# A change to a kernel

A Trainium2 kernel in raw Bass. Each change is traced through the code before it is run; then its result is given, and at the end why.

## The inputs

From the reference program:

~~~python
kernel_name = 'mk_flamingo_gated_d2_seqx_r8_c5c51d'
~~~

The reference program's inputs, by name, type and shape:

~~~text
x: float32 [128, 64, 128]
ctx_1024: float32 [128, 64, 128]
mask_1x1xSxS2_ik0: int32 [1, 1, 64, 64]
g_xattn: float32 [2]
g_ffn: float32 [2]
L0_xattn_Wq: float32 [128, 128]
L0_xattn_bq: float32 [128]
L0_xattn_Wk: float32 [128, 128]
L0_xattn_bk: float32 [128]
L0_xattn_Wv: float32 [128, 128]
L0_xattn_bv: float32 [128]
L0_xattn_Wo: float32 [128, 128]
L0_xattn_bo: float32 [128]
L0_ffn_gate_w: float32 [128, 4]
L0_ffn_gate_b: float32 [4]
L0_ffn_dp_w1: float32 [128, 64]
L0_ffn_dp_b1: float32 [64]
L0_ffn_dp_w2: float32 [64, 1]
L0_ffn_dp_b2: float32 [1]
L0_ffn_ew1: float32 [4, 128, 256]
L0_ffn_eb1: float32 [4, 256]
L0_ffn_ew2: float32 [4, 256, 128]
L0_ffn_eb2: float32 [4, 128]
L1_xattn_Wq: float32 [128, 128]
L1_xattn_bq: float32 [128]
L1_xattn_Wk: float32 [128, 128]
L1_xattn_bk: float32 [128]
L1_xattn_Wv: float32 [128, 128]
L1_xattn_bv: float32 [128]
L1_xattn_Wo: float32 [128, 128]
L1_xattn_bo: float32 [128]
L1_ffn_w1: float32 [512, 128]
L1_ffn_conv_w: float32 [512, 1, 3]
L1_ffn_conv_b: float32 [512]
L1_ffn_w2: float32 [128, 512]
~~~

## The kernel

This version passes the check below. Parts that the changes do not touch are left out, as marked.

~~~python
import math
import concourse.bass as bass
from concourse import mybir
from contextlib import ExitStack
F32 = mybir.dt.float32
BF16 = mybir.dt.bfloat16
I32 = mybir.dt.int32
ALU = mybir.AluOpType
ACT = mybir.ActivationFunctionType
AX = mybir.AxisListType
P = 128
B, S, D = 128, 64, 128
H, HD = 16, 8
BT = P // S
T = B // BT
NPAIR = H // 2
JH, RQ = 4, 4
E, HE = 4, 256
EC = E * HE // P
DPH = 64
GW = E + DPH
F = 512
FC = F // P
TAPS = 3
VW = HD + 1
LN_EPS = 1e-5
Q_EPS = 1e-5
SCALE = 1.0 / math.sqrt(HD)
NEG = 1e30
ROUND = 1.5 * 2.0 ** 23
C_ID, C_ONE, C_J, C_R, C_H, C_TIE, C_THR, C_POW, C_RND, C_EPS, C_NEG = \
    0, 128, 256, 260, 264, 266, 282, 285, 286, 287, 288
C_ALL = 289
def build(nc, a, out):
    with ExitStack() as ctx:
        def sb(name, shape, dt=F32):
            return ctx.enter_context(nc.sbuf_tensor(name, shape, dt))
        def sem(name):
            return ctx.enter_context(nc.semaphore(name))
        bank = [ctx.enter_context(nc.psum_tensor(f"bank{i}", [P, 512], F32)) for i in range(8)]
        const = sb("const", [P, C_ALL])
# ... lines 42 to 49 left out
        b_col = sb("b_col", [P, 2, 3])
# ... lines 51 to 64 left out
        ew1 = sb("ew1", [P, EC, P])
        eb1 = sb("eb1", [P, EC])
        ew2 = sb("ew2", [P, EC, P])
        eb2 = sb("eb2", [P, E, P])
# ... lines 69 to 82 left out
        xn = sb("xn", [P, 2, D])
# ... lines 84 to 87 left out
        vb = sb("vb", [P, 2, NPAIR, BT, 2, VW])
# ... lines 89 to 91 left out
        rden = sb("rden", [P, H])
        o_n = sb("o_n", [P, 2, P])
        o_t = sb("o_t", [P, P])
        mxt = sb("mxt", [P, 2, P])
        hid = sb("hid", [P, 2, EC, P])
        gl = sb("gl", [P, GW])
# ... lines 98 to 101 left out
        gm = sb("gm", [P, 1])
        ge = sb("ge", [P, E])
# ... lines 104 to 106 left out
        g_ew = sb("g_ew", [P, E])
        g_sum = sb("g_sum", [P, 1])
        g_rs = sb("g_rs", [P, 1])
        gwt = sb("gwt", [P, 2, E])
        eb_t = sb("eb_t", [P, E, P])
        eb_acc = sb("eb_acc", [P, 2, P])
        y_acc = sb("y_acc", [P, 2, P])
# ... lines 114 to 140 left out
        def wait(eng, name, value):
            if isinstance(value, int) and value <= 0:
                return
            eng.wait_ge(s[name], value)
        def run_tiles(eng, step, lead, lag, lo=2):
            n = (T - lead - lo) // 2
            for t in range(-lead, lo):
                step(t, t % 2, lambda k: 0 <= t + k < T)
            with eng.Fori(0, n) as i:
                for par in range(2):
                    step(i * 2 + (lo + par), par, lambda k: True)
            for t in range(lo + 2 * n, T + lag):
                step(t, t % 2, lambda k: 0 <= t + k < T)
        def x_tile(t):
            return x_all[:, bass.ds(t * D, D)]
        def ln_stats(dve, f, t, par):
            n = f * T + t
            if f == 0:
                dve.wait_ge(x_in[par], (t + (2 - par)) * 8)
            else:
                wait(dve, (None, "x_attn", "y_v", "x_attn")[f], (0, t + 1, 4 * t + 4, T + t + 1)[f])
            wait(dve, "ln_mv", n - 1)
            dve.bn_stats(ln_st[:, par, :], x_tile(t)).then_inc(s["ln"], 1)
        def ln_mean_ready(dve, f, t):
            n = f * T + t
            wait(dve, "ln_ready", LN_STEPS * (n - 1))
            wait(dve, "ln", n + 1)
        def ln_mean(dve, par):
            dve.bn_aggr(ln_mv[:, par, :], ln_st[:, par, :]).then_inc(s["ln_mv"], 1)
        LN_STEPS = 4
        def ln_rstd(pool, f, t, par):
            n = f * T + t
            m = LN_STEPS * n
            def step(out, a, b, op):
                pool.tensor_tensor(out, a, b, op).then_inc(s["ln_ready"], 1)
            wait(pool, "ln_mv", n + 1)
            wait(pool, "xn_ready", n - 1)
            step(ln_ve[:, par, :], ln_mv[:, par, 1:2], const[:, C_EPS:C_EPS + 1], ALU.add)
            step(ln_nm[:, par, :], ln_mv[:, par, 0:1], const[:, C_NEG:C_NEG + 1], ALU.mult)
            pool.wait_ge(s["ln_ready"], m + 2)
            step(ln_rs[:, par, :], ln_ve[:, par, :], const[:, C_POW:C_POW + 1], ALU.pow)
            pool.wait_ge(s["ln_ready"], m + 3)
            step(ln_nr[:, par, :], ln_nm[:, par, :], ln_rs[:, par, :], ALU.mult)
        def ln_apply(act, f, t, par, free, free_at):
            n = f * T + t
            wait(act, "ln_ready", LN_STEPS * (n + 1))
            wait(act, free, free_at)
            act.activation(xn[:, par, :], x_tile(t), ACT.Identity, bias=ln_nr[:, par, :],
                           scale=ln_rs[:, par, :]).then_inc(s["xn_ready"], 1)
# ... lines 190 to 192 left out
            def load(dst, src, name):
                sp.dma_start(dst, src).then_inc(s[name], 16)
            def col(v):
                return v.rearrange("(p o) -> p o", o=1)
# ... lines 197 to 210 left out
            def load_ctx(L, t, par):
                wait(sp, "xc_tr", L * T + t - 1)
                sp.dma_start(ctx_in[:, par, :], c_d[bass.ds(t * P, P), :]).then_inc(ctx_ld[par], 16)
            def attention0(t, par, has):
                if has(3):
                    if not isinstance(t, int) or t + 3 >= 2:
                        wait(sp, "ln", t + 2)
                    sp.dma_start(x_all[:, bass.ds((t + 3) * D, D)], x_d[bass.ds((t + 3) * P, P), :])\
                        .then_inc(x_in[1 - par], 16)
                if has(1):
                    load_ctx(0, t + 1, 1 - par)
# ... lines 222 to 238 left out
            def attention1(t, par, has):
                if has(1):
                    load_ctx(1, t + 1, 1 - par)
            run_tiles(sp, attention1, 1, 0)
            def store(t, par, has):
                wait(sp, "x_out", t + 1)
                sp.dma_start(o_d[bass.ds(t * P, P), :], x_tile(t)).then_inc(stored, 16)
            run_tiles(sp, store, 0, 0)
            sp.wait_ge(stored, 16 * T)
        MOE_LOADS = 6 + E * 5
        @block.gpsimd
        def _(pool):
            pool.memset(xtap[:], 0.0).then_inc(s["ones_set"], 1)
            pool.wait_ge(s["const_in"], 16)
            def attention(L):
                def step(t, par, has):
                    if has(3):
                        ln_rstd(pool, 2 * L, t + 3, 1 - par)
                    if has(1):
                        n = L * T + t + 1
                        wait(pool, "xn_ready", 2 * L * T + t + 2)
                        pool.tensor_tensor(x_tile(t + 1), x_tile(t + 1), bo_row[:, L, :], ALU.add)\
                            .then_inc(s["bo_added"], 1)
                return step
            pool.wait_ge(s["setup_v"], 2)
            run_tiles(pool, attention(0), 3, 0)
            def experts(t, par, has):
                if has(3):
                    ln_rstd(pool, 1, t + 3, 1 - par)
                if has(0):
                    wait(pool, "gate_done", t + 1)
                    wait(pool, "eb_added", t)
                    pool.tensor_tensor(eb_t[:, 0, :], eb2[:, 0, :], gwt[:, par, 0:1].to_broadcast([P, P]), ALU.mult)\
                        .then_inc(s["eb_v"], 1)
                    for e in range(1, E):
                        pool.tensor_scalar(eb_t[:, e, :], eb2[:, e, :], gwt[:, par, e:e + 1], 0.0, ALU.mult, ALU.add)\
                            .then_inc(s["eb_v"], 1)
                    pool.wait_ge(s["eb_v"], t * 6 + 4)
                    pool.tensor_tensor(eb_acc[:, :, :], eb_t[:, 0:2, :], eb_t[:, 2:4, :], ALU.add).then_inc(s["eb_v"], 1)
                    pool.wait_ge(s["eb_v"], t * 6 + 5)
                    pool.tensor_tensor(eb_t[:, 0, :], eb_acc[:, 0, :], eb_acc[:, 1, :], ALU.add).then_inc(s["eb_v"], 1)
                    pool.wait_ge(s["eb_v"], t * 6 + 6)
                    wait(pool, "xn_ready", T + t + 1)
                    pool.tensor_tensor(x_tile(t), x_tile(t), eb_t[:, 0, :], ALU.add).then_inc(s["eb_added"], 1)
            run_tiles(pool, experts, 3, 0)
            run_tiles(pool, attention(1), 3, 0)
            def ffn(t, par, has):
                if has(4):
                    ln_rstd(pool, 3, t + 4, par)
            run_tiles(pool, ffn, 4, 0, lo=4)
        @block.scalar
        def _(act):
# ... lines 291 to 298 left out
            def attention(L):
                def step(t, par, has):
                    n = L * T + t
                    o = 1 - par
                    if has(-2):
                        wait(act, "o_tr", n - 1)
                        wait(act, "wo_mm", n - 2)
                        act.activation(o_t[:], bank[7][:, 0:P], ACT.Identity, bias=b_col[:, L, 2:3])\
                            .then_inc(s["o_copied"], 1)
                    if has(1):
                        wait(act, "xc_tr", n + 2)
                        wait(act, "qkv_mm", n)
                        act.activation(xct[:, o, :, :, :, :].rearrange("p a b c k -> p (a b) c k"),
                                       bank[4][:, 0:2 * P].rearrange("p (a k) -> p a k", k=S).unsqueeze(2)
                                       .to_broadcast([P, 2 * BT, 2, S]), ACT.Copy).then_inc(s["xc_copied"], 1)
                    if has(-1):
                        for half in range(2):
                            wait(act, "p_tr", 2 * (n - 1) + half + 1)
                            wait(act, "pv_mm", n - 1)
                            act.activation(prob_t[:, 4 * half:4 * half + 4, :], bank[2 + half][:], ACT.Copy)\
                                .then_inc(s["p_copied"], 1)
                    if has(0):
                        for half in range(2):
                            wait(act, "sub_done", 2 * n + half + 1)
                            v = prob[:, par, half * 512:(half + 1) * 512]
                            act.activation(v, v, ACT.Exp, scale=SCALE).then_inc(s["exp_done"], 1)
                    if has(2):
                        ln_apply(act, 2 * L, t + 2, par, "xc_tr", n + 1)
                return step
            run_tiles(act, attention(0), 3, 2)
            def experts(t, par, has):
                o = 1 - par
                if has(1):
                    wait(act, "mx_tr", t + 2)
                    wait(act, "hid_mm", 2 * t)
                    wait(act, "gate_mm", t)
                    act.activation(mxt[:, o, :], bank[4][:, 0:P], ACT.Copy).then_inc(s["mx_copied"], 1)
                if has(0):
                    wait(act, "gate_v", 12 * t + 3)
                    act.activation(ge[:], gl[:, 0:E], ACT.Exp, bias=gm[:]).then_inc(s["exp_gate"], 1)
                    wait(act, "hid_mm", 2 * t + 2)
                    wait(act, "y_mm", t - 1)
                    for c in range(4, EC):
                        act.activation(hid[:, par, c, :], bank[1][:, (c - 4) * P:(c - 3) * P], ACT.Relu,
                                       bias=eb1[:, c:c + 1]).then_inc(s["hid_a"], 1)
                if has(2):
                    ln_apply(act, 1, t + 2, par, "mx_tr", t + 1)
            act.wait_ge(s["moe_w_in"], 16 * MOE_LOADS)
            run_tiles(act, experts, 3, 0)
            run_tiles(act, attention(1), 3, 2)
# ... lines 349 to 353 left out
            def ffn(t, par, has):
                o = 1 - par
                if has(-2):
                    wait(act, "sc_ready", t + 2)
                    wait(act, "q2_tr", t - 3)
                    act.activation(q2[:, par, :], hact[:, par, :], ACT.Identity, scale=sc_q[:, o, 1:2],
                                   bias=const[:, C_RND:C_RND + 1]).then_inc(s["q2_ready"], 1)
                if has(-1):
                    wait(act, "hpre_done", t)
                    wait(act, "h_max", t - 2)
                    act.activation(hact[:, o, :], hpre[:, o, :], ACT.Silu).then_inc(s["silu_done"], 1)
                if has(1):
                    wait(act, "sc_ready", t + 2)
                    wait(act, "xq_ready", t + 1)
                    act.activation(q1[:], xn[:, o, :], ACT.Identity, scale=sc_q[:, o, 0:1],
                                   bias=const[:, C_RND:C_RND + 1]).then_inc(s["q1_done"], 1)
                if has(3):
                    wait(act, "q1_done", t + 2)
                    ln_apply(act, 3, t + 3, o, "x_max", t + 2)
                if has(1):
                    wait(act, "xq_tr", t + 2)
                    wait(act, "conv_mm", t)
                    src = bank[4][:, 0:P].rearrange("p (b s) -> p b s", b=BT)
                    act.activation(xtap[:, o, 0, :, 1:S], src[:, :, 0:S - 1], ACT.Copy)
                    act.activation(xtap[:, o, 1, :, :], src, ACT.Copy)
                    act.activation(xtap[:, o, 2, :, 0:S - 1], src[:, :, 1:S], ACT.Copy).then_inc(s["xq_copied"], 1)
            run_tiles(act, ffn, 4, 2, lo=4)
        @block.vector
        def _(dve):
# ... lines 383 to 409 left out
            for r in range(RQ):
                dve.tensor_scalar(q_mask[:, 1, r, :].rearrange("p (b s) -> p b s", b=BT),
                                  bank[6][:, 0:S].unsqueeze(1).to_broadcast([P, BT, S]),
                                  const[:, C_R + r:C_R + r + 1], None, ALU.mult).then_inc(s["setup_v"], 1)
            def attention(L):
                def step(t, par, has):
                    n = L * T + t
                    o = 1 - par
                    if has(0):
                        for half in range(2):
                            wait(dve, "scores_mm", 2 * n + half + 1)
                            sc = bank[half][:].rearrange("p (h k) -> p h k", k=S)
                            m = smax[:, half * 8:half * 8 + 8]
                            wait(dve, "sub_done", 2 * n + half - 1)
                            dve.tensor_reduce(m, sc, AX.X, ALU.max).then_inc(s["smax_done"], 1)
                            dve.wait_ge(s["smax_done"], 2 * n + half + 1)
                            wait(dve, "p_tr", 2 * (n - 1))
                            dve.tensor_tensor(prob[:, par, half * 512:(half + 1) * 512].rearrange("p (h k) -> p h k", k=S),
                                              sc, m.unsqueeze(2).to_broadcast([P, 8, S]), ALU.subtract)\
                                .then_inc(s["sub_done"], 1)
                    if has(3):
                        ln_stats(dve, 2 * L, t + 3, o)
                    if has(-2):
                        wait(dve, "wo_mm", n - 1)
                        wait(dve, "bo_added", n - 1)
                        dve.tensor_tensor(x_tile(t - 2), bank[7][:, P:2 * P], x_tile(t - 2), ALU.add)\
                            .then_inc(s["x_attn"], 1)
                    if has(1):
                        wait(dve, "qkv_mm", n + 2)
                        wait(dve, "scores_mm", 2 * n)
                        dve.scalar_tensor_tensor(
# ... lines 441 to 443 left out
                        dve.scalar_tensor_tensor(
                            out=kj[:, o, :, :], in0=bank[5][:, P:2 * P].unsqueeze(1).to_broadcast([P, JH, P]),
                            scalar=b_col[:, L, 1:2],
                            in1=const[:, C_J:C_J + JH].unsqueeze(2).to_broadcast([P, JH, P]),
                            op0=ALU.add, op1=ALU.mult).then_inc(s["qk_ready"], 1)
                    if has(-1):
                        wait(dve, "pv_mm", n)
                        wait(dve, "o_tr", n - 2)
                        ov = bank[6][:, 0:NPAIR * BT * 2 * VW].rearrange("p (i b h v) -> p i b h v", i=NPAIR, b=BT, h=2)
                        rv = rden[:].rearrange("p (i h) -> p i h", h=2)
                        onv = o_n[:, o, :].rearrange("p (i h v) -> p i h v", i=NPAIR, h=2)
                        wait(dve, "o_norm", 2 * (n - 1))
                        for b in range(BT):
                            q = slice(b * S, (b + 1) * S)
                            dve.reciprocal(rv[q], ov[q, :, b, :, HD]).then_inc(s["rden_done"], 1)
                        dve.wait_ge(s["rden_done"], 2 * n)
                        for b in range(BT):
                            q = slice(b * S, (b + 1) * S)
                            dve.tensor_tensor(onv[q], ov[q, :, b, :, 0:HD],
                                              rv[q].unsqueeze(3).to_broadcast([S, NPAIR, 2, HD]), ALU.mult)\
                                .then_inc(s["o_norm"], 1)
                    if has(1):
                        wait(dve, "pv_mm", n)
                    if has(3):
                        ln_mean_ready(dve, 2 * L, t + 3)
                    if has(1):
                        for b in range(BT):
                            dve.tensor_tensor(
                                vb[:, o, :, b, :, 0:HD],
                                bank[5][:, (2 + b) * P:(3 + b) * P].rearrange("p (i h v) -> p i h v", i=NPAIR, h=2),
                                const[:, C_H:C_H + 2].unsqueeze(1).unsqueeze(3).to_broadcast([P, NPAIR, 2, HD]),
                                ALU.mult).then_inc(s["v_ready"], 1)
                    if has(3):
                        ln_mean(dve, o)
                return step
            run_tiles(dve, attention(0), 3, 2)
            dve.wait_ge(s["moe_w_in"], 16 * MOE_LOADS)
            dve.tensor_scalar(thr[:], const[:, C_THR:C_THR + E - 1], dp_b2[:], None, ALU.subtract)\
                .then_inc(s["setup_v"], 1)
            dve.wait_ge(s["setup_v"], 8)
            def experts(t, par, has):
                o = 1 - par
                if has(0):
                    G = 12 * t
                    def gate(ins):
                        ins.then_inc(s["gate_v"], 1)
                    wait(dve, "gate_mm", t + 1)
                    wait(dve, "exp_gate", t)
                    lg = gl[:, 0:E]
                    gate(dve.tensor_tensor(gl[:], bank[5][:, 0:GW], gate_b[:], ALU.add))
                    dve.wait_ge(s["gate_v"], G + 1)
                    gate(dve.scalar_tensor_tensor(out=gj[:], in0=gl[:, E:GW], scalar=0.0, in1=dp_w2[:],
                                                  op0=ALU.max, op1=ALU.mult, accum_out=gz[:]))
                    gate(dve.tensor_reduce(gm[:], lg, AX.X, ALU.max, negate=True))
                    l_row = lg.unsqueeze(1).to_broadcast([P, E, E])
                    l_col = lg.unsqueeze(2).to_broadcast([P, E, E])
                    tie = const[:, C_TIE:C_TIE + E * E].rearrange("p (e f) -> p e f", e=E)
                    gate(dve.tensor_tensor(g_gt[:], l_row, l_col, ALU.is_gt))
                    gate(dve.tensor_tensor(g_eq[:], l_row, l_col, ALU.is_equal))
                    dve.wait_ge(s["gate_v"], G + 5)
                    gate(dve.tensor_tensor(g_eq[:], g_eq[:], tie, ALU.mult))
                    gate(dve.tensor_scalar(gs3[:], thr[:], gz[:], 1.0, ALU.is_le, ALU.add, accum_out=gk[:]))
                    dve.wait_ge(s["gate_v"], G + 7)
                    gate(dve.tensor_tensor(g_gt[:], g_gt[:], g_eq[:], ALU.add))
                    dve.wait_ge(s["gate_v"], G + 8)
                    gate(dve.tensor_reduce(g_rank[:], g_gt[:], AX.X, ALU.add))
                    wait(dve, "hid_mm", 2 * t + 1)
                    wait(dve, "y_mm", t - 1)
                    for c in range(4):
                        dve.tensor_scalar(hid[:, par, c, :], bank[0][:, c * P:(c + 1) * P], eb1[:, c:c + 1], 0.0,
                                          ALU.add, ALU.max).then_inc(s["hid_v"], 1)
                    wait(dve, "exp_gate", t + 1)
                    dve.wait_ge(s["gate_v"], G + 9)
                    gate(dve.scalar_tensor_tensor(out=g_ew[:], in0=g_rank[:], scalar=gk[:], in1=ge[:],
                                                  op0=ALU.is_lt, op1=ALU.mult, accum_out=g_sum[:]))
                    dve.wait_ge(s["gate_v"], G + 10)
                    gate(dve.reciprocal(g_rs[:], g_sum[:]))
                    dve.wait_ge(s["gate_v"], G + 11)
                    wait(dve, "y_v", 4 * (t - 1))
                    wait(dve, "eb_added", t - 1)
                    gate(dve.tensor_scalar(g_ew[:], g_ew[:], g_rs[:], None, ALU.mult))
                    dve.wait_ge(s["gate_v"], G + 12)
                    dve.tensor_scalar(gwt[:, par, :], g_ew[:], tg[:, 2:3], None, ALU.mult).then_inc(s["gate_done"], 1)
                def combine(e):
                    src = x_tile(t - 1) if e == 0 else y_acc[:, (e - 1) % 2, :]
                    dst = x_tile(t - 1) if e == E - 1 else y_acc[:, e % 2, :]
                    if e:
                        dve.wait_ge(s["y_v"], 4 * (t - 1) + e)
                    else:
                        wait(dve, "gate_done", t)
                    dve.scalar_tensor_tensor(out=dst, in0=bank[6][:, e * P:(e + 1) * P],
                                             scalar=gwt[:, o, e:e + 1], in1=src, op0=ALU.mult, op1=ALU.add)\
                        .then_inc(s["y_v"], 1)
                if has(-1):
                    wait(dve, "y_mm", t)
                    wait(dve, "eb_added", t)
                    for e in range(3):
                        combine(e)
                if has(3):
                    ln_stats(dve, 1, t + 3, o)
                    ln_mean_ready(dve, 1, t + 3)
                if has(-1):
                    combine(3)
                if has(3):
                    ln_mean(dve, o)
            run_tiles(dve, experts, 3, 1)
            run_tiles(dve, attention(1), 3, 2)
            dve.wait_ge(s["ffn_w_in"], 64)
            dve.tensor_reduce(f_s[:, 0:1], f_w1[:].rearrange("p c d -> p (c d)"), AX.X, ALU.add,
                              apply_absolute_value=True).then_inc(s["ffn_sum"], 1)
# ... lines 554 to 557 left out
            def tern(ins):
                k[0] += 1
                ins.then_inc(s["tern"], 1)
                dve.wait_ge(s["tern"], k[0])
# ... lines 562 to 641 left out
        def _(pe):
            def tr(dst, src):
                return pe.transpose(dst, src, ident)
# ... lines 645 to 657 left out
            def attention(L):
                def step(t, par, has):
                    n = L * T + t
                    o = 1 - par
                    if has(0):
                        wait(pe, "qk_ready", 2 * n + 2)
                        for half in range(2):
# ... lines 665 to 669 left out
                            for rr in range(2):
                                r = half * 2 + rr
                                for b in range(BT):
                                    q = slice(b * S, (b + 1) * S)
                                    last = pe.matmul(bank[half][q, rr * 256:(rr + 1) * 256], qq[:, par, r, q],
                                                     kj[:, par, :, q], start=(L == 0), stop=True,
                                                     skip_group_check=True)
                            last.then_inc(s["scores_mm"], 1)
                    if has(-2):
                        wait(pe, "o_norm", 2 * (n - 1))
                        wait(pe, "x_attn", n - 2)
                        tr(bank[7][:, 0:P], o_n[:, par, :]).then_inc(s["o_tr"], 1)
                    if has(1):
                        wait(pe, "xn_ready", 2 * L * T + t + 2)
                        wait(pe, "xc_copied", n + 1)
                        tr(bank[4][:, 0:P], xn[:, o, :])
                        pe.wait_ge(ctx_ld[o], L * T * 8 + (t + 1 + 1 + par) * 8)
                        tr(bank[4][:, P:2 * P], ctx_in[:, o, :]).then_inc(s["xc_tr"], 1)
                    if has(-1):
                        for half in range(2):
                            wait(pe, "exp_done", 2 * (n - 1) + half + 1)
                            wait(pe, "p_copied", 2 * (n - 2) + half + 1)
                            for i in range(4):
                                c = (half * 4 + i) * P
# ... lines 694 to 710 left out
                    if has(-1):
# ... lines 712 to 714 left out
                        for i in range(NPAIR):
                            w = BT * 2 * VW
                            last = pe.matmul(bank[6][:, i * w:(i + 1) * w], prob_t[:, i, :],
                                             vb[:, o, i, :, :, :].rearrange("p b h v -> p (b h v)"),
                                             start=True, stop=True)
                        last.then_inc(s["pv_mm"], 1)
                return step
            run_tiles(pe, attention(0), 3, 2)
            def experts(t, par, has):
                o = 1 - par
                if has(1):
                    wait(pe, "xn_ready", T + t + 2)
                    wait(pe, "mx_copied", t + 1)
                    tr(bank[4][:, 0:P], xn[:, o, :]).then_inc(s["mx_tr"], 1)
                if has(0):
                    wait(pe, "mx_copied", t + 1)
                    wait(pe, "gate_v", 12 * t - 11)
                    pe.matmul(bank[5][:, 0:GW], mxt[:, par, :], gate_w[:], start=True, stop=True)\
                        .then_inc(s["gate_mm"], 1)
                    for half in range(2):
                        wait(pe, "hid_v" if half == 0 else "hid_a", 4 * t)
                        for c in range(4):
                            last = pe.matmul(bank[half][:, c * P:(c + 1) * P], ew1[:, half * 4 + c, :],
                                             mxt[:, par, :], start=True, stop=True)
                        last.then_inc(s["hid_mm"], 1)
                if has(-1):
                    wait(pe, "hid_v", 4 * t)
                    wait(pe, "hid_a", 4 * t)
                    wait(pe, "y_v", 4 * (t - 1))
                    for e in range(E):
                        for c in range(2):
                            last = pe.matmul(bank[6][:, e * P:(e + 1) * P], hid[:, o, 2 * e + c, :],
                                             ew2[:, 2 * e + c, :], start=(c == 0), stop=(c == 1))
                    last.then_inc(s["y_mm"], 1)
            pe.wait_ge(s["x_attn"], T)
            pe.wait_ge(s["moe_w_in"], 16 * MOE_LOADS)
            run_tiles(pe, experts, 3, 1)
            pe.wait_ge(s["y_v"], 4 * T)
            run_tiles(pe, attention(1), 3, 2)
            pe.wait_ge(s["x_attn"], 2 * T)
# ... lines 755 to 766 left out
            def ffn(t, par, has):
                o = 1 - par
                if has(0):
                    wait(pe, "xq_copied", t + 1)
                    wait(pe, "hpre_done", t - 1)
                    for tap in range(TAPS):
                        last = pe.matmul(bank[par][:], xtap[:, par, tap, :, :].rearrange("p b s -> p (b s)"), f_wk[:, tap, :],
                                         start=(tap == 0), stop=(tap == TAPS - 1))
                    last.then_inc(s["conv_mm"], 1)
                if has(1):
                    wait(pe, "xq_ready", t + 2)
                    wait(pe, "xq_copied", t + 1)
                    tr(bank[4][:, 0:P], xdq[:, o, :]).then_inc(s["xq_tr"], 1)
                if has(-3):
                    wait(pe, "q2_copied", t - 2)
                    wait(pe, "x_out", t - 3)
                    for c in range(FC):
                        last = pe.matmul(bank[6][:, 0:P], q2t[:, o, c * P:(c + 1) * P], f_w2t[:, c, :],
                                         start=(c == 0), stop=(c == FC - 1))
                    last.then_inc(s["out_mm"], 1)
                if has(-2):
                    wait(pe, "q2_ready", t - 1)
                    wait(pe, "q2_copied", t - 2)
                    for c in range(FC):
                        last = tr(bank[5][:, c * P:(c + 1) * P], q2[:, par, c * P:(c + 1) * P])
                    last.then_inc(s["q2_tr"], 1)
# ... lines 793 to 815 left out
_INS = ['x', 'ctx_1024', 'mask_1x1xSxS2_ik0', 'g_xattn', 'g_ffn'] + [
# ... lines 817 to 819 left out
def kernel(**inputs):
# ... lines 821 to 825 left out
    for name in _INS:
        v = np.ascontiguousarray(inputs[name])
        arrays[f"in_{name}"] = v
        aps[name] = nc.dram_tensor(f"in_{name}", v.shape, mybir.dt.from_np(v.dtype), kind="ExternalInput").ap()
    arrays["in_const"] = constants(np)
    aps["const"] = nc.dram_tensor("in_const", (P, C_ALL), F32, kind="ExternalInput").ap()
    out = nc.dram_tensor("out_x", (B, S, D), F32, kind="ExternalOutput").ap()
# ... lines 833 to 836 left out
~~~

## The check

Each version is built for the chip and then run in the instruction-level simulator with its race detector on. The run must end, and the outputs must be finite and agree with the reference within bounds. A version can fail by a data race, a semaphore race, a deadlock, NaN or inf, wrong values, a read of memory that it has not written, or a refusal by the build. The simulator fills memory that was never written with NaN and refuses most reads of bytes that still belong to an earlier tile.

## Change 1, to the kernel above

~~~diff
--- before.py
+++ after.py
@@ -265,22 +265,22 @@
             def experts(t, par, has):
                 if has(3):
                     ln_rstd(pool, 1, t + 3, 1 - par)
-                if has(0):
-                    wait(pool, "gate_done", t + 1)
-                    wait(pool, "eb_added", t)
-                    pool.tensor_tensor(eb_t[:, 0, :], eb2[:, 0, :], gwt[:, par, 0:1].to_broadcast([P, P]), ALU.mult)\
+                if has(-1):
+                    wait(pool, "gate_done", t)
+                    wait(pool, "eb_added", t - 1)
+                    pool.tensor_tensor(eb_t[:, 0, :], eb2[:, 0, :], gwt[:, 1 - par, 0:1].to_broadcast([P, P]), ALU.mult)\
                         .then_inc(s["eb_v"], 1)
                     for e in range(1, E):
-                        pool.tensor_scalar(eb_t[:, e, :], eb2[:, e, :], gwt[:, par, e:e + 1], 0.0, ALU.mult, ALU.add)\
+                        pool.tensor_scalar(eb_t[:, e, :], eb2[:, e, :], gwt[:, 1 - par, e:e + 1], 0.0, ALU.mult, ALU.add)\
                             .then_inc(s["eb_v"], 1)
-                    pool.wait_ge(s["eb_v"], t * 6 + 4)
+                    pool.wait_ge(s["eb_v"], (t - 1) * 6 + 4)
                     pool.tensor_tensor(eb_acc[:, :, :], eb_t[:, 0:2, :], eb_t[:, 2:4, :], ALU.add).then_inc(s["eb_v"], 1)
-                    pool.wait_ge(s["eb_v"], t * 6 + 5)
+                    pool.wait_ge(s["eb_v"], (t - 1) * 6 + 5)
                     pool.tensor_tensor(eb_t[:, 0, :], eb_acc[:, 0, :], eb_acc[:, 1, :], ALU.add).then_inc(s["eb_v"], 1)
-                    pool.wait_ge(s["eb_v"], t * 6 + 6)
-                    wait(pool, "xn_ready", T + t + 1)
-                    pool.tensor_tensor(x_tile(t), x_tile(t), eb_t[:, 0, :], ALU.add).then_inc(s["eb_added"], 1)
-            run_tiles(pool, experts, 3, 0)
+                    pool.wait_ge(s["eb_v"], (t - 1) * 6 + 6)
+                    wait(pool, "xn_ready", T + t)
+                    pool.tensor_tensor(x_tile(t - 1), x_tile(t - 1), eb_t[:, 0, :], ALU.add).then_inc(s["eb_added"], 1)
+            run_tiles(pool, experts, 3, 1)
             run_tiles(pool, attention(1), 3, 0)
             def ffn(t, par, has):
                 if has(4):
@@ -300,17 +300,17 @@
                 def step(t, par, has):
                     n = L * T + t
                     o = 1 - par
-                    if has(-2):
-                        wait(act, "o_tr", n - 1)
-                        wait(act, "wo_mm", n - 2)
-                        act.activation(o_t[:], bank[7][:, 0:P], ACT.Identity, bias=b_col[:, L, 2:3])\
-                            .then_inc(s["o_copied"], 1)
                     if has(1):
                         wait(act, "xc_tr", n + 2)
                         wait(act, "qkv_mm", n)
                         act.activation(xct[:, o, :, :, :, :].rearrange("p a b c k -> p (a b) c k"),
                                        bank[4][:, 0:2 * P].rearrange("p (a k) -> p a k", k=S).unsqueeze(2)
                                        .to_broadcast([P, 2 * BT, 2, S]), ACT.Copy).then_inc(s["xc_copied"], 1)
+                    if has(-2):
+                        wait(act, "o_tr", n - 1)
+                        wait(act, "wo_mm", n - 2)
+                        act.activation(o_t[:], bank[7][:, 0:P], ACT.Identity, bias=b_col[:, L, 2:3])\
+                            .then_inc(s["o_copied"], 1)
                     if has(-1):
                         for half in range(2):
                             wait(act, "p_tr", 2 * (n - 1) + half + 1)
@@ -328,21 +328,21 @@
             run_tiles(act, attention(0), 3, 2)
             def experts(t, par, has):
                 o = 1 - par
+                if has(0):
+                    wait(act, "gate_v", 12 * t + 3)
+                    act.activation(ge[:], gl[:, 0:E], ACT.Exp, bias=gm[:]).then_inc(s["exp_gate"], 1)
+                if has(2):
+                    ln_apply(act, 1, t + 2, par, "mx_tr", t + 1)
                 if has(1):
                     wait(act, "mx_tr", t + 2)
                     wait(act, "hid_mm", 2 * t)
-                    wait(act, "gate_mm", t)
                     act.activation(mxt[:, o, :], bank[4][:, 0:P], ACT.Copy).then_inc(s["mx_copied"], 1)
                 if has(0):
-                    wait(act, "gate_v", 12 * t + 3)
-                    act.activation(ge[:], gl[:, 0:E], ACT.Exp, bias=gm[:]).then_inc(s["exp_gate"], 1)
                     wait(act, "hid_mm", 2 * t + 2)
                     wait(act, "y_mm", t - 1)
                     for c in range(4, EC):
-                        act.activation(hid[:, par, c, :], bank[1][:, (c - 4) * P:(c - 3) * P], ACT.Relu,
+                        act.activation(hid[:, par, c, :], bank[2 * par + 1][:, (c - 4) * P:(c - 3) * P], ACT.Relu,
                                        bias=eb1[:, c:c + 1]).then_inc(s["hid_a"], 1)
-                if has(2):
-                    ln_apply(act, 1, t + 2, par, "mx_tr", t + 1)
             act.wait_ge(s["moe_w_in"], 16 * MOE_LOADS)
             run_tiles(act, experts, 3, 0)
             run_tiles(act, attention(1), 3, 2)
@@ -415,6 +415,32 @@
                 def step(t, par, has):
                     n = L * T + t
                     o = 1 - par
+                    if has(-2):
+                        wait(dve, "pv_mm", n - 1)
+                        wait(dve, "o_tr", n - 3)
+                        ov = bank[6][:, 0:NPAIR * BT * 2 * VW].rearrange("p (i b h v) -> p i b h v", i=NPAIR, b=BT, h=2)
+                        rv = rden[:].rearrange("p (i h) -> p i h", h=2)
+                        onv = o_n[:, par, :].rearrange("p (i h v) -> p i h v", i=NPAIR, h=2)
+                        wait(dve, "o_norm", 2 * (n - 2))
+                        for b in range(BT):
+                            q = slice(b * S, (b + 1) * S)
+                            dve.reciprocal(rv[q], ov[q, :, b, :, HD]).then_inc(s["rden_done"], 1)
+                    if has(0):
+                        wait(dve, "pv_mm", n - 1)
+                        wait(dve, "qkv_mm", n + 1)
+                        for b in range(BT):
+                            dve.tensor_tensor(
+                                vb[:, par, :, b, :, 0:HD],
+                                bank[5][:, (2 + b) * P:(3 + b) * P].rearrange("p (i h v) -> p i h v", i=NPAIR, h=2),
+                                const[:, C_H:C_H + 2].unsqueeze(1).unsqueeze(3).to_broadcast([P, NPAIR, 2, HD]),
+                                ALU.mult).then_inc(s["v_ready"], 1)
+                    if has(-2):
+                        dve.wait_ge(s["rden_done"], 2 * (n - 1))
+                        for b in range(BT):
+                            q = slice(b * S, (b + 1) * S)
+                            dve.tensor_tensor(onv[q], ov[q, :, b, :, 0:HD],
+                                              rv[q].unsqueeze(3).to_broadcast([S, NPAIR, 2, HD]), ALU.mult)\
+                                .then_inc(s["o_norm"], 1)
                     if has(0):
                         for half in range(2):
                             wait(dve, "scores_mm", 2 * n + half + 1)
@@ -429,11 +455,7 @@
                                 .then_inc(s["sub_done"], 1)
                     if has(3):
                         ln_stats(dve, 2 * L, t + 3, o)
-                    if has(-2):
-                        wait(dve, "wo_mm", n - 1)
-                        wait(dve, "bo_added", n - 1)
-                        dve.tensor_tensor(x_tile(t - 2), bank[7][:, P:2 * P], x_tile(t - 2), ALU.add)\
-                            .then_inc(s["x_attn"], 1)
+                        ln_mean_ready(dve, 2 * L, t + 3)
                     if has(1):
                         wait(dve, "qkv_mm", n + 2)
                         wait(dve, "scores_mm", 2 * n)
@@ -446,51 +468,49 @@
                             scalar=b_col[:, L, 1:2],
                             in1=const[:, C_J:C_J + JH].unsqueeze(2).to_broadcast([P, JH, P]),
                             op0=ALU.add, op1=ALU.mult).then_inc(s["qk_ready"], 1)
-                    if has(-1):
-                        wait(dve, "pv_mm", n)
-                        wait(dve, "o_tr", n - 2)
-                        ov = bank[6][:, 0:NPAIR * BT * 2 * VW].rearrange("p (i b h v) -> p i b h v", i=NPAIR, b=BT, h=2)
-                        rv = rden[:].rearrange("p (i h) -> p i h", h=2)
-                        onv = o_n[:, o, :].rearrange("p (i h v) -> p i h v", i=NPAIR, h=2)
-                        wait(dve, "o_norm", 2 * (n - 1))
-                        for b in range(BT):
-                            q = slice(b * S, (b + 1) * S)
-                            dve.reciprocal(rv[q], ov[q, :, b, :, HD]).then_inc(s["rden_done"], 1)
-                        dve.wait_ge(s["rden_done"], 2 * n)
-                        for b in range(BT):
-                            q = slice(b * S, (b + 1) * S)
-                            dve.tensor_tensor(onv[q], ov[q, :, b, :, 0:HD],
-                                              rv[q].unsqueeze(3).to_broadcast([S, NPAIR, 2, HD]), ALU.mult)\
-                                .then_inc(s["o_norm"], 1)
-                    if has(1):
-                        wait(dve, "pv_mm", n)
-                    if has(3):
-                        ln_mean_ready(dve, 2 * L, t + 3)
-                    if has(1):
-                        for b in range(BT):
-                            dve.tensor_tensor(
-                                vb[:, o, :, b, :, 0:HD],
-                                bank[5][:, (2 + b) * P:(3 + b) * P].rearrange("p (i h v) -> p i h v", i=NPAIR, h=2),
-                                const[:, C_H:C_H + 2].unsqueeze(1).unsqueeze(3).to_broadcast([P, NPAIR, 2, HD]),
-                                ALU.mult).then_inc(s["v_ready"], 1)
                     if has(3):
                         ln_mean(dve, o)
+                    if has(-2):
+                        wait(dve, "wo_mm", n - 1)
+                        wait(dve, "bo_added", n - 1)
+                        dve.tensor_tensor(x_tile(t - 2), bank[7][:, P:2 * P], x_tile(t - 2), ALU.add)\
+                            .then_inc(s["x_attn"], 1)
                 return step
-            run_tiles(dve, attention(0), 3, 2)
+            run_tiles(dve, attention(0), 3, 2, lo=4)
             dve.wait_ge(s["moe_w_in"], 16 * MOE_LOADS)
             dve.tensor_scalar(thr[:], const[:, C_THR:C_THR + E - 1], dp_b2[:], None, ALU.subtract)\
                 .then_inc(s["setup_v"], 1)
             dve.wait_ge(s["setup_v"], 8)
             def experts(t, par, has):
                 o = 1 - par
-                if has(0):
-                    G = 12 * t
-                    def gate(ins):
-                        ins.then_inc(s["gate_v"], 1)
+                G = 12 * t
+                lg = gl[:, 0:E]
+                def gate(ins):
+                    ins.then_inc(s["gate_v"], 1)
+                def combine(e):
+                    if not has(-2):
+                        return
+                    src = x_tile(t - 2) if e == 0 else y_acc[:, (e - 1) % 2, :]
+                    dst = x_tile(t - 2) if e == E - 1 else y_acc[:, e % 2, :]
+                    if e:
+                        dve.wait_ge(s["y_v"], 4 * (t - 2) + e)
+                    else:
+                        wait(dve, "y_mm", t - 1)
+                        wait(dve, "eb_added", t - 1)
+                        wait(dve, "gate_done", t - 1)
+                        wait(dve, "y_v", 4 * (t - 2))
+                    dve.scalar_tensor_tensor(out=dst, in0=bank[6 + par][:, e * P:(e + 1) * P],
+                                             scalar=gwt[:, par, e:e + 1], in1=src, op0=ALU.mult, op1=ALU.add)\
+                        .then_inc(s["y_v"], 1)
+                def relu(c):
+                    dve.tensor_scalar(hid[:, par, c, :], bank[2 * par][:, c * P:(c + 1) * P], eb1[:, c:c + 1], 0.0,
+                                      ALU.add, ALU.max).then_inc(s["hid_v"], 1)
+                if has(0):
                     wait(dve, "gate_mm", t + 1)
                     wait(dve, "exp_gate", t)
-                    lg = gl[:, 0:E]
                     gate(dve.tensor_tensor(gl[:], bank[5][:, 0:GW], gate_b[:], ALU.add))
+                combine(0)
+                if has(0):
                     dve.wait_ge(s["gate_v"], G + 1)
                     gate(dve.scalar_tensor_tensor(out=gj[:], in0=gl[:, E:GW], scalar=0.0, in1=dp_w2[:],
                                                   op0=ALU.max, op1=ALU.mult, accum_out=gz[:]))
@@ -500,54 +520,48 @@
                     tie = const[:, C_TIE:C_TIE + E * E].rearrange("p (e f) -> p e f", e=E)
                     gate(dve.tensor_tensor(g_gt[:], l_row, l_col, ALU.is_gt))
                     gate(dve.tensor_tensor(g_eq[:], l_row, l_col, ALU.is_equal))
+                combine(1)
+                if has(0):
                     dve.wait_ge(s["gate_v"], G + 5)
                     gate(dve.tensor_tensor(g_eq[:], g_eq[:], tie, ALU.mult))
                     gate(dve.tensor_scalar(gs3[:], thr[:], gz[:], 1.0, ALU.is_le, ALU.add, accum_out=gk[:]))
+                combine(2)
+                if has(0):
                     dve.wait_ge(s["gate_v"], G + 7)
                     gate(dve.tensor_tensor(g_gt[:], g_gt[:], g_eq[:], ALU.add))
+                combine(3)
+                if has(0):
                     dve.wait_ge(s["gate_v"], G + 8)
                     gate(dve.tensor_reduce(g_rank[:], g_gt[:], AX.X, ALU.add))
+                if has(3):
+                    ln_stats(dve, 1, t + 3, o)
+                if has(0):
                     wait(dve, "hid_mm", 2 * t + 1)
                     wait(dve, "y_mm", t - 1)
-                    for c in range(4):
-                        dve.tensor_scalar(hid[:, par, c, :], bank[0][:, c * P:(c + 1) * P], eb1[:, c:c + 1], 0.0,
-                                          ALU.add, ALU.max).then_inc(s["hid_v"], 1)
+                    relu(0)
                     wait(dve, "exp_gate", t + 1)
                     dve.wait_ge(s["gate_v"], G + 9)
                     gate(dve.scalar_tensor_tensor(out=g_ew[:], in0=g_rank[:], scalar=gk[:], in1=ge[:],
                                                   op0=ALU.is_lt, op1=ALU.mult, accum_out=g_sum[:]))
+                if has(3):
+                    ln_mean_ready(dve, 1, t + 3)
+                if has(0):
+                    relu(1)
                     dve.wait_ge(s["gate_v"], G + 10)
                     gate(dve.reciprocal(g_rs[:], g_sum[:]))
+                if has(3):
+                    ln_mean(dve, o)
+                if has(0):
+                    relu(2)
                     dve.wait_ge(s["gate_v"], G + 11)
+                    gate(dve.tensor_scalar(g_ew[:], g_ew[:], g_rs[:], None, ALU.mult))
+                    relu(3)
+                    dve.wait_ge(s["gate_v"], G + 12)
                     wait(dve, "y_v", 4 * (t - 1))
                     wait(dve, "eb_added", t - 1)
-                    gate(dve.tensor_scalar(g_ew[:], g_ew[:], g_rs[:], None, ALU.mult))
-                    dve.wait_ge(s["gate_v"], G + 12)
                     dve.tensor_scalar(gwt[:, par, :], g_ew[:], tg[:, 2:3], None, ALU.mult).then_inc(s["gate_done"], 1)
-                def combine(e):
-                    src = x_tile(t - 1) if e == 0 else y_acc[:, (e - 1) % 2, :]
-                    dst = x_tile(t - 1) if e == E - 1 else y_acc[:, e % 2, :]
-                    if e:
-                        dve.wait_ge(s["y_v"], 4 * (t - 1) + e)
-                    else:
-                        wait(dve, "gate_done", t)
-                    dve.scalar_tensor_tensor(out=dst, in0=bank[6][:, e * P:(e + 1) * P],
-                                             scalar=gwt[:, o, e:e + 1], in1=src, op0=ALU.mult, op1=ALU.add)\
-                        .then_inc(s["y_v"], 1)
-                if has(-1):
-                    wait(dve, "y_mm", t)
-                    wait(dve, "eb_added", t)
-                    for e in range(3):
-                        combine(e)
-                if has(3):
-                    ln_stats(dve, 1, t + 3, o)
-                    ln_mean_ready(dve, 1, t + 3)
-                if has(-1):
-                    combine(3)
-                if has(3):
-                    ln_mean(dve, o)
-            run_tiles(dve, experts, 3, 1)
-            run_tiles(dve, attention(1), 3, 2)
+            run_tiles(dve, experts, 3, 2)
+            run_tiles(dve, attention(1), 3, 2, lo=4)
             dve.wait_ge(s["ffn_w_in"], 64)
             dve.tensor_reduce(f_s[:, 0:1], f_w1[:].rearrange("p c d -> p (c d)"), AX.X, ALU.add,
                               apply_absolute_value=True).then_inc(s["ffn_sum"], 1)
@@ -675,16 +689,16 @@
                                                      kj[:, par, :, q], start=(L == 0), stop=True,
                                                      skip_group_check=True)
                             last.then_inc(s["scores_mm"], 1)
-                    if has(-2):
-                        wait(pe, "o_norm", 2 * (n - 1))
-                        wait(pe, "x_attn", n - 2)
-                        tr(bank[7][:, 0:P], o_n[:, par, :]).then_inc(s["o_tr"], 1)
                     if has(1):
                         wait(pe, "xn_ready", 2 * L * T + t + 2)
                         wait(pe, "xc_copied", n + 1)
                         tr(bank[4][:, 0:P], xn[:, o, :])
                         pe.wait_ge(ctx_ld[o], L * T * 8 + (t + 1 + 1 + par) * 8)
                         tr(bank[4][:, P:2 * P], ctx_in[:, o, :]).then_inc(s["xc_tr"], 1)
+                    if has(-2):
+                        wait(pe, "o_norm", 2 * (n - 1))
+                        wait(pe, "x_attn", n - 2)
+                        tr(bank[7][:, 0:P], o_n[:, par, :]).then_inc(s["o_tr"], 1)
                     if has(-1):
                         for half in range(2):
                             wait(pe, "exp_done", 2 * (n - 1) + half + 1)
@@ -722,28 +736,28 @@
             run_tiles(pe, attention(0), 3, 2)
             def experts(t, par, has):
                 o = 1 - par
-                if has(1):
-                    wait(pe, "xn_ready", T + t + 2)
-                    wait(pe, "mx_copied", t + 1)
-                    tr(bank[4][:, 0:P], xn[:, o, :]).then_inc(s["mx_tr"], 1)
                 if has(0):
                     wait(pe, "mx_copied", t + 1)
                     wait(pe, "gate_v", 12 * t - 11)
                     pe.matmul(bank[5][:, 0:GW], mxt[:, par, :], gate_w[:], start=True, stop=True)\
                         .then_inc(s["gate_mm"], 1)
                     for half in range(2):
-                        wait(pe, "hid_v" if half == 0 else "hid_a", 4 * t)
+                        wait(pe, "hid_v" if half == 0 else "hid_a", 4 * (t - 1))
                         for c in range(4):
-                            last = pe.matmul(bank[half][:, c * P:(c + 1) * P], ew1[:, half * 4 + c, :],
+                            last = pe.matmul(bank[2 * par + half][:, c * P:(c + 1) * P], ew1[:, half * 4 + c, :],
                                              mxt[:, par, :], start=True, stop=True)
                         last.then_inc(s["hid_mm"], 1)
+                if has(1):
+                    wait(pe, "xn_ready", T + t + 2)
+                    wait(pe, "mx_copied", t + 1)
+                    tr(bank[4][:, 0:P], xn[:, o, :]).then_inc(s["mx_tr"], 1)
                 if has(-1):
                     wait(pe, "hid_v", 4 * t)
                     wait(pe, "hid_a", 4 * t)
-                    wait(pe, "y_v", 4 * (t - 1))
+                    wait(pe, "y_v", 4 * (t - 2))
                     for e in range(E):
                         for c in range(2):
-                            last = pe.matmul(bank[6][:, e * P:(e + 1) * P], hid[:, o, 2 * e + c, :],
+                            last = pe.matmul(bank[6 + o][:, e * P:(e + 1) * P], hid[:, o, 2 * e + c, :],
                                              ew2[:, 2 * e + c, :], start=(c == 0), stop=(c == 1))
                     last.then_inc(s["y_mm"], 1)
             pe.wait_ge(s["x_attn"], T)
~~~

### Trace

1. Hunks in order.
- Pool `experts`: eb work moves from tile t to t-1, `gwt[:, 1 - par]`, lag 0 to 1; touches eb_t, eb_acc, x_tile, eb_v, eb_added.
- Act `attention`: the o_t copy (bank 7) goes after the xct copy (bank 4).
- Act `experts`: gate Exp first, then `ln_apply`, then the mxt copy without its `gate_mm` wait; relu reads `bank[2 * par + 1]`.
- Vector `attention`: normalisation of t-1 becomes t-2, o_n[par]; V for t+1 becomes V for t, vb[par]; x_attn goes last; `ln_mean_ready` earlier; lo=4.
- Vector `experts`: combine of t-1 becomes t-2 from `bank[6 + par]`, interleaved with the gate and relu; relu reads `bank[2 * par]`; lag 2.
- Tensor `attention`: xc transposes before the o_n transpose.
- Tensor `experts`: gate and hid before mx_tr; hid in banks 0/1 or 2/3; y in `bank[6 + o]`, waiting `y_v` 4(t-2).

2. Loop bounds, T=64. With lo=4, n=(64-3-4)//2=28: static t=-3..3, loop 4..59, tail 60..65. With lo=2, n=29: loop 2..59. Could `has` be True wrongly in a loop? The largest t+3 is 62, the smallest t-2 is 0. The `o_tr` wait n-3 is 1 at t=4; the `y_v` wait 4(t-2) is 0 at t=2. No negative register value arises.

3. Attention normalisation. Tile n-2 waits `pv_mm` n-1, which is its own matmul. o_n[par] was last read by the transpose of tile n-4, covered by `o_tr` n-3. rden is covered by `o_norm` 2(n-2), and its reads by `rden_done` 2(n-1). Static t=2, L=0: 1, skipped, skipped, 2. t=4: 3, 1, 4, 6. t=65: 64, 62, 126, 128. The transpose at the same t reads `o_n[:, par, :]` behind `o_norm` 2(n-1), so the parity matches.

4. Does the next pv matmul overwrite bank 6 while it is still being normalised? At step t the tensor queue issues the o_n transpose behind `o_norm` 2(n-1) before pv of t-1, so tile t-2 has been consumed. Bank 6 is safe without any unseen line.

5. V. Tile t writes vb[par]; its former reader is pv of t-2, covered by `pv_mm` n-1; bank 5 is filled by `qkv_mm` n+1. The tensor-side waits before the qkv writes and most of those before pv are left out. In the base, V(t+1) came after both the qk work and the normalisation that the printed waits cover, so no printed transitive path covered it. The `v_ready` totals per tile are unchanged, two each. The new V(t) needs only tensor work of step t-1, so a wait for it at tensor step t can be satisfied. V(63) happens at t=63, and lag steps skip it through `has(0)`.

6. Attention cycle check. Tensor step t: scores(t) need qk_ready of vector step t-1; xc_tr needs scalar step t-1's copy; o_tr(t-2) needs the start of vector step t and `x_attn` n-2, tile t-3, which ends vector step t-1. Scalar step t asks for xc_tr, then o_tr, then p_tr, in the order that tensor now issues. Vector's closing x_attn needs `wo_mm` n-1, tensor step t. Each arrow points to the same step in issue order, or an earlier one. The o_tr write to bank 7 also waits for `x_attn`, keeping it clear of the vector read.

7. Layer norm. `ln_mean_ready` still precedes `ln_mean`, asking `ln` n+1 and `ln_ready` 4(n-1), meaning tile n-2's reads of ln_mv are over. Pool supplied that two steps earlier.

8. hid banks. Tile t uses banks 2par and 2par+1; the previous user is tile t-2, and the waits `hid_v`/`hid_a` 4(t-1) cover tiles up to t-2. At t=2 that is 4, so tile 0 is consumed. Readers use `bank[2 * par]` (vector) and `bank[2 * par + 1]` (scalar): different banks at any moment. Did attention leave banks 2, 3 or 7 busy? `pe.wait_ge(s["x_attn"], T)` follows all of their consumers, and `pe.wait_ge(s["y_v"], 4 * T)` guards the way back.

9. y banks. Tensor step t computes tile t-1 in bank 6+o; tile t-3 used it before, and `y_v` 4(t-2) counts tiles 0..t-3. Vector step t reads tile t-2 in bank 6+par, the same parity, behind `y_mm` t-1. Each expert's pair of matmuls runs to its end before the next `start`. The flag clears bits and not data, as the Trainium skill's PSUM page states, so finished columns survive.

10. Is dropping `gate_mm` before the mxt copy a race? mxt[o] was last read by gate(t-1) and hid(t-1). `hid_mm` 2t is incremented by the last hid(t-1) matmul, issued after gate(t-1). The TensorE page of the Trainium skill says matmuls start and complete in program order, so that increment covers the gate.

11. hid and gwt slots. Relu waits `y_mm` t-1, which frees hid[par] from tile t-2, on both engines. gwt[par] is rewritten after `y_v` 4(t-1) and `eb_added` t-1, so combine(t-2) and pool's tile t-2 have both read it. Pool at step t reads `gwt[:, 1 - par]` for t-1 behind `gate_done` t: parity and count agree.

12. Pool counts: 4+1+1 increments per tile, bases (t-1)*6. At t=1 the waits are 4, 5, 6; at t=64 they are 382, 383, 384. `eb_added` t-1 protects eb_t[:, 0], read by the final add. That add follows `xn_ready` T+t, the normalised read of tile t-1. The combine then starts from x_tile(t-2) behind `eb_added` t-1.

13. Vector gate chain. combine's `y_v` waits 4(t-2)+e order the y_acc ping-pong; the e=0 wait 4(t-2) orders the previous tile's last read. The in-place g_ew scaling follows G+11, and the gwt read follows G+12. Could g_ew of the next tile overwrite it before gwt(t-1) has read it? Both are VectorE instructions, whose queue the PSUM page calls strict FIFO, and this is a read followed by a much later write. gl and gm are rewritten only after `exp_gate` t; ge is rewritten after gate_v 12t+3, beyond the previous reader at 12t-2.

14. Expert cycles. Vector step t needs gate_mm of tensor step t, which needs the mxt copy of scalar step t-1. Scalar step t's first act is Exp, needing only gate_v 12t+3, before vector's `exp_gate` t+1. `ln_apply(t+2)` needs pool step t-1's leading rstd and vector step t-1's `ln_mean`. Tensor mx_tr(t+1) needs xn from scalar step t-1. combine(t-2) needs tensor and pool steps t-1. At t=65: `y_mm` 64 from tensor t=64, `eb_added` 64 from pool t=64. No cycle or shortfall remains.

15. Forecast. No count or parity fails in the printed lines. The riskiest access is the shifted V read of bank 5 against the next qkv write, whose tensor-side wait is left out. On the printed side, `wait(dve, "qkv_mm", n + 1)` closes the data arrival and the unchanged `v_ready` totals keep any such wait meaningful. The version should pass.

Verdict before the run: it passes the check (chance of passing: 87 in 100).

### Result

The version passed the check.

## Why change 1 passed

A near version failed with a data race:

~~~text
RaceCondition: Single-core race (core 0)
WRITE(y_acc) without proper synchronization with prior op READ(y_acc) which is DVE instruction #2447, but this WRITE is only synchronized with DVE instructions through #2446.
Prior Instruction I-2625 : DVE TensorScalarPtr wait:S[y_v]>=251 out=[dt.float32@x_all_set+7936:[[8192, 128], [1, 128]]] in=[dt.float32@bank6_set+384:[[512, 128], [1, 128]], dt.float32@gwt_set+3:[[8, 128], [1, 1]], dt.float32@y_acc_set:[[256, 128], [1, 128]]] op0=AluOpType.mult reverse0=False op1=AluOpType.add reverse1=False apply_transpose=False is_tensor_scalar_addr=False is_scalar_tensor_tensor=True is_tensor_tensor_scan=False negate_second_output=False  update:S[y_v]++1
[cut]
~~~

From that version to this one:

~~~diff
--- before.py
+++ after.py
@@ -499,4 +499,5 @@
                         wait(dve, "eb_added", t - 1)
                         wait(dve, "gate_done", t - 1)
+                        wait(dve, "y_v", 4 * (t - 2))
                     dve.scalar_tensor_tensor(out=dst, in0=bank[6 + par][:, e * P:(e + 1) * P],
                                              scalar=gwt[:, par, e:e + 1], in1=src, op0=ALU.mult, op1=ALU.add)\
~~~

It holds at the tail of the expert loop. `combine(3)` reads `y_acc[:, 0, :]`; the next tile's `combine(0)` overwrites that slot. The line that orders them is `wait(dve, "y_v", 4 * (t - 2))`.

The near version lacks it. Its message names the reader: `S[y_v]>=251` is 4·62+3, and x_all offset 7936 is 62·128, so this is `combine(3)` of tile 62 at t=64. The writer, likely `combine(0)` of tile 63 at t=65, is ordered only through #2446; the read is #2447. The added wait is 252 there, which requires all four increments of tiles 0 to 62.

On steps up to t=63 the gate chain's `wait(dve, "y_v", 4 * (t - 1))` also covers that read. At t=64 `has(0)` is false and the chain is gone. The `y_mm` path does not help: the tensor side now waits `4 * (t - 2)`, so `y_mm` 64 carries only `y_v` 248. In the kernel before the change, `y_mm` 64 carried 252 through `wait(pe, "y_v", 4 * (t - 1))`.

The rule comes from the message: on VectorE the detector wants a same-engine write after a read synchronized, by a wait or an explicit drain. Harm on a chip: not run.

The trace in hindsight. The forecast was right. Step 13 decided it: "the e=0 wait 4(t-2) orders the previous tile's last read" names the real line, but without running t=65 (252 against 251).

Step 13 also closes g_ew with "a read followed by a much later write" on a strict FIFO queue. The message rejects that kind of reason for y_acc; what covers g_ew is a later wait such as `dve.wait_ge(s["gate_v"], G + 9)`, reached after the earlier gwt read.

Step 15 calls the bank 5 V read "the riskiest access"; the near run shows a fault at y_acc instead. Steps 5 and 15 rested partly on left-out tensor waits; the pass settles that doubt for the simulator only. The other recounted values (28 and 29 trips, 382 to 384, 12t-2) hold.

To carry over. When a software pipeline gains a lag step and a cross-engine wait is loosened, recheck single-buffered scratch reused by one engine in the tail trips, where the guarded work that carried the other waits no longer runs.
